# A change to a kernel

A Trainium2 kernel in Tile. Each change is traced through the code before it is run; then its result is given, and at the end why.

## The inputs

From the reference program:

~~~python
kernel_name = 'mk_adj_seq_d4_adj_128_1134f4'
~~~

The reference program's inputs, by name, type and shape:

~~~text
x: float32 [8, 2048, 128]
adj: int32 [2048, 2048]
L0_gnn_Wq: float32 [128, 128]
L0_gnn_Wk: float32 [128, 128]
L0_gnn_Wv: float32 [128, 128]
L0_gnn_Wo: float32 [128, 128]
L0_gnn_bo: float32 [128]
L0_gnn_ln1_g: float32 [128]
L0_gnn_ln1_b: float32 [128]
L0_gnn_W1: float32 [128, 256]
L0_gnn_b1: float32 [256]
L0_gnn_W2: float32 [256, 128]
L0_gnn_b2: float32 [128]
L0_gnn_ln2_g: float32 [128]
L0_gnn_ln2_b: float32 [128]
L1_gnn_Wq: float32 [128, 128]
L1_gnn_Wk: float32 [128, 128]
L1_gnn_Wv: float32 [128, 128]
L1_gnn_Wo: float32 [128, 128]
L1_gnn_bo: float32 [128]
L1_gnn_ln1_g: float32 [128]
L1_gnn_ln1_b: float32 [128]
L1_gnn_W1: float32 [128, 256]
L1_gnn_b1: float32 [256]
L1_gnn_W2: float32 [256, 128]
L1_gnn_b2: float32 [128]
L1_gnn_ln2_g: float32 [128]
L1_gnn_ln2_b: float32 [128]
L2_gnn_W: float32 [128, 128]
L2_gnn_a_src: float32 [128]
L2_gnn_a_dst: float32 [128]
L2_gnn_ln_gamma: float32 [128]
L2_gnn_ln_beta: float32 [128]
L3_gnn_W: float32 [128, 128]
L3_gnn_a_src: float32 [128]
L3_gnn_a_dst: float32 [128]
L3_gnn_ln_gamma: float32 [128]
L3_gnn_ln_beta: float32 [128]
~~~

## The kernel

This version passes the check below. Parts that the changes do not touch are left out, as marked.

~~~python
from contextlib import ExitStack
import concourse.bass as bass
import concourse.tile as tile
from concourse import mybir
from concourse.masks import make_identity
from concourse._compat import with_exitstack
F32 = mybir.dt.float32
F16 = mybir.dt.float16
BF16 = mybir.dt.bfloat16
FP8 = mybir.dt.float8e4
I32 = mybir.dt.int32
AF = mybir.ActivationFunctionType
ALU = mybir.AluOpType
AX = mybir.AxisListType
P = 128
B, N, D = 8, 2048, 128
NT = N // P
NH = 8
HD = 16
FF = 256
NEG = -1e30
CLAMP = 1e29
EPS = 1e-5
SLOPE = 0.2
NB = 8
CHUNK = 4 * NB * (D + 2)
KVB = 6
SCALED = 2
BASE, MANY, FOLD = 28, 16, 2
CAPS = [BASE + FOLD, 23, 21, 20, 19, 18, 18, 17, 16, 16, 15, 14, 14, 13, 12, 11]
EARLY = (((8, 3), (12, 2), (16, 1)), ((8, 3), (12, 1)))
ORDER = {2: ((0, 0, 12), (1, 0, 8), (0, 12, 16), (1, 8, 12)),
         4: ((0, 0, 8), (1, 0, 8), (0, 8, 16), (1, 8, 12))}
SEG = 128
BINS = 64
SUM_MIN, SUM_MAX = 1e-25, 1e30
SCORE_MAX = 80.0
def split(s, n):
    k = -(-s // n)
    return [s // k + (i < s % k) for i in range(k)]
def cut(k, end, n):
    res = []
    for m in split(end - k, n):
        res.append((k, m, False))
        k += m
    return res
def pieces(l, n):
    done, res = [0] * NT, []
    if l > 0:
        for t, k, end in ORDER[n]:
            res += [(t, *c) for c in cut(k, end, n)]
            done[t] = end
    for t in range(NT):
        chunks = cut(done[t], CAPS[t] if t > 0 else BASE, n)
        if t == 0:
            chunks.insert(l == 0, (BASE, FOLD, True))
        res += [(t, *c) for c in chunks]
    return res
@with_exitstack
def sparse_path(ctx: ExitStack, tc: tile.TileContext, ins: dict, out: bass.AP, flag: bass.AP):
    nc = tc.nc
    const = ctx.enter_context(tc.tile_pool(name="const", bufs=1))
    work = ctx.enter_context(tc.tile_pool(name="work", bufs=2))
    small = ctx.enter_context(tc.tile_pool(name="small", bufs=2))
    dram = ctx.enter_context(tc.tile_pool(name="dram", bufs=1, space=bass.MemoryType.DRAM))
    pacc = ctx.enter_context(tc.tile_pool(name="pacc", bufs=2, space=bass.MemoryType.PSUM))
    pw = ctx.enter_context(tc.tile_pool(name="pw", bufs=1, space=bass.MemoryType.PSUM))
    pm = ctx.enter_context(tc.tile_pool(name="pm", bufs=3, space=bass.MemoryType.PSUM))
    def misc():
        return pm.tile([P, 512], F32, tag="m", name="m")
    ident = const.tile([P, P], F32, name="ident")
    make_identity(nc, ident)
    ident_bf = const.tile([P, P], BF16, name="ident_bf")
    nc.vector.tensor_copy(ident_bf, ident)
    ones_bf = const.tile([P, P], BF16, name="ones_bf")
    nc.vector.memset(ones_bf, 1.0)
    center = const.tile([P, P], F32, name="center")
    nc.vector.tensor_scalar_add(center, ident, -1.0 / P)
    onesc = const.tile([P, 1], F32, name="onesc")
    nc.vector.memset(onesc, 1.0)
    half = const.tile([P, 8], F32, name="half")
    nc.vector.memset(half, -0.5)
    spread = const.tile([P, P], F32, name="spread")
# ... lines 84 to 87 left out
    merge = const.tile([P, P], F32, name="merge")
# ... lines 89 to 92 left out
    group = const.tile([P, P // MANY], F32, name="group")
# ... lines 94 to 96 left out
    eps = const.tile([P, 1], F32, name="eps")
    nc.vector.memset(eps, (EPS / D) ** 0.5)
    iota1 = const.tile([P, N], F16, name="iota1")
    nc.gpsimd.iota(iota1, [[1, N]], base=1, channel_multiplier=0, allow_small_or_imprecise_dtypes=True)
    node = const.tile([P, NT], F32, name="node")
    nc.gpsimd.iota(node, [[P, NT]], base=0, channel_multiplier=1, allow_small_or_imprecise_dtypes=True)
    bufs = [const.tile([P, CHUNK], F32, name=f"kv{i}") for i in range(KVB)]
    turn = [-1]
    def buffer():
        turn[0] += 1
        return bufs[turn[0] % KVB]
    kept = [dram.tile([P, B * P], F32, name=f"kept{t}") for t in range(NT)]
    perm = const.tile([P, NT], I32, name="perm")
    lists = const.tile([P, sum(CAPS)], I32, name="lists")
    lmask = const.tile([P, sum(CAPS)], F32, name="lmask")
    first = [sum(CAPS[:t]) for t in range(NT)]
    sorted_lists = const.tile([P, BASE + CAPS[1]], I32, name="sorted_lists")
    ranks = dram.tile([N, 1], F32, name="ranks")
    own = const.tile([P, NT, B], F32, name="own")
    score = const.tile([P, 2, NT, 2 * B], F32, name="score")
    over = const.tile([P, 2, NT], F32, name="over")
    found = dram.tile([N, N // SEG * 8], F32, name="found")
    dmin = const.tile([P, 4, NT], F32, name="dmin")
    dmax = const.tile([P, 4, NT], F32, name="dmax")
    pair = pw.tile([P, 512], F32, name="pair")
    def load(name, shape, src=None):
        t = const.tile(shape, F32, name=f"w_{name}")
        nc.scalar.dma_start(t, ins[name] if src is None else src)
        return t
    spare = [0, work.tile([P, NB * 2 * D], F32, tag="rows", name="spare", bufs=1)]
    def line(n):
        if spare[0] + n > NB * 2 * D:
            spare[:] = [0, work.tile([P, 2, 4, P], F32, tag="hT", name="spare1", bufs=1)]
            spare[1] = spare[1].rearrange("p f b c -> p (f b c)")
        spare[0] += n
        return spare[1][:1, spare[0] - n : spare[0]]
    def row(name, n):
        t = line(n)
        nc.scalar.dma_start(t, ins[name].rearrange("p a b -> p (a b)") if n > D else ins[name])
        return t
    W = {}
# ... lines 138 to 147 left out
    for l in (2, 3):
        W[l] = {
            "h": const.tile([P, D + 2], F32, name=f"w_L{l}_h"),
# ... lines 151 to 155 left out
    last_g = const.tile([P, D], F32, name="last_g")
    last_b = const.tile([P, D], F32, name="last_b")
    for t, k in ((last_g, "ln_gamma"), (last_b, "ln_beta")):
        src = ins[f"L3_gnn_{k}"]
        nc.scalar.dma_start(t, bass.AP(tensor=src.tensor, offset=src.offset, ap=[[0, P], [1, D]]))
    part = line(384)
    def parts(row, k):
        n = row.shape[-1]
        t = const.tile([P, n], BF16, name=f"parts_{k}")
        nc.vector.memset(t, 0.0)
        for i in range(3):
            h = part.bitcast(BF16)[:, :n]
            nc.vector.tensor_copy(h, row)
            nc.vector.tensor_copy(t[32 * i : 32 * i + 1, :], h)
            if i < 2:
                nc.vector.tensor_sub(row, row, h)
        return t
    def fold(w, gain, offset_col, columns):
        pr = pair
        nc.tensor.matmul(pr[:1, :columns], offset_col, w[:, :columns], start=True, stop=True)
        yield
        r = line(columns)
        nc.vector.tensor_copy(r, pr[:1, :columns])
        nc.vector.tensor_scalar_mul(w[:, :columns], w[:, :columns], gain)
        return r
    def centered(w):
        m = small.tile([P, 1], F32, tag="mean", name="mean")
        m = m[: w.shape[0], :]
        nc.vector.tensor_reduce(m, w, axis=AX.X, op=ALU.add)
        nc.vector.tensor_scalar_mul(m, m, -1.0 / D)
        nc.vector.tensor_scalar_add(w, w, m)
    def residual(gain, k):
        t = const.tile([P, P], F32, name=f"res_{k}")
        nc.vector.tensor_scalar_mul(t, center, gain)
        return t
    def prepare():
        gain = offset = offset_row = None
        for l in (0, 1):
# ... lines 194 to 208 left out
            for f in range(2):
                nc.tensor.matmul(
                    pb[:, f : f + 1], w["1"][:, f * P : (f + 1) * P], b1, start=f == 0, stop=f == 1,
                    skip_group_check=True,
                )
            yield
# ... lines 215 to 224 left out
        for l in (2, 3):
            w = W[l]
            pa = pair
            nc.tensor.matmul(pa[:, :2], w["T"], w["col"][:, 2:4], start=True, stop=True)
            yield
            nc.vector.tensor_copy(w["h"][:, D : D + 2], pa[:, :2])
            centered(w["h"][:, :D])
            w["bias"] = parts((yield from fold(w["h"], gain, offset, D + 2)), f"h{l}")
            w["res1"] = residual(gain, f"1_{l}")
            centered(offset_row)
            w["row_z"] = parts(offset_row, f"z{l}")
            gain, offset, offset_row = w["col"][:, 0:1], w["col"][:, 1:2], w["row"]
    def width(l):
        return NB * (2 * D if l < 2 else D + 2)
    tables = [dram.tile([N + (l > 1), width(l)], F32, name=f"table{l}") for l in range(4)]
    x_rows = ins["x_nodes"]
    def state_tile():
        return work.tile([P, B, P], F32, tag="xT", name="xT", bufs=3)
    def load_state(t):
        xT = state_tile()
        nc.sync.dma_start(xT.rearrange("p b n -> p (b n)"), kept[t])
        return xT
    def gather(l, index, dst):
        nc.gpsimd.indirect_dma_start(
            out=dst, out_offset=None, in_=tables[l][:, :],
            in_offset=bass.IndirectOffsetOnAxis(ap=index, axis=0),
            bounds_check=N - (l < 2), oob_is_err=False,
        )
    def transpose4(src):
        pt = misc()
        for j in range(4):
            nc.tensor.transpose(pt[:, j * P : (j + 1) * P], src[:, j, :], ident)
        return pt.rearrange("p (b c) -> p b c", c=P)
    def fetch_state(t, box):
        x = work.tile([P, B, D], F32, tag="xn", name="xs", bufs=1)
        nc.gpsimd.indirect_dma_start(
            out=x.rearrange("p b d -> p (b d)"), out_offset=None, in_=x_rows,
            in_offset=bass.IndirectOffsetOnAxis(ap=perm[:, t : t + 1], axis=0),
        )
        box["x"] = state_tile()
        for _ in range(3):
            yield
        for i in range(0, B, 4):
            pt = transpose4(x[:, i : i + 4, :])
            yield
            nc.scalar.copy(box["x"][:, i : i + 4, :], pt)
        box["ready"] = True
        yield
    def find_lists(t):
        every = work.tile([P, N // SEG * 8], F32, tag="cand", name="cand", bufs=3)
        nc.gpsimd.indirect_dma_start(
            out=every, out_offset=None, in_=found,
            in_offset=bass.IndirectOffsetOnAxis(ap=perm[:, t : t + 1], axis=0),
        )
        for _ in range(12):
# ... lines 280 to 282 left out
        top = small.tile([P, 48], F32, tag="top", name="top")
# ... lines 284 to 290 left out
        if t == 0:
            few = small.tile([P, 1], F32, tag="few", name="few", bufs=1)
# ... lines 293 to 299 left out
            own = small.tile([P, P // MANY, FOLD], F32, tag="own", name="own", bufs=1)
# ... lines 301 to 310 left out
        far = small.tile([P, 48], F32, tag="far", name="far")
# ... lines 312 to 318 left out
    def order_lists(t):
        n = (BASE, CAPS[1])[t]
        mine = lists[:, first[t] : first[t] + n]
        place = small.tile([P, BASE], F32, tag="place", name="place", bufs=1)
# ... lines 323 to 331 left out
        for _ in range(6):
            yield
        key = small.tile([P, 32], F32, tag="key", name="key", bufs=1)
# ... lines 335 to 339 left out
        top = small.tile([P, 48], F32, tag="top", name="top")
# ... lines 341 to 345 left out
        for i, b in EARLY[t]:
            late = small.tile([P, 1], F32, tag="late", name="late", bufs=1)
# ... lines 348 to 359 left out
    def folded_sums(w, box):
        columns = w.shape[-1]
        ps = misc()[:, :columns]
        for i in range(FOLD):
            nc.tensor.matmul(ps, merge, w[:, i, :], start=i == 0, stop=i == FOLD - 1)
        box["folded"] = small.tile([P, columns], F32, tag="folded", name="folded", bufs=1)
        nc.scalar.copy(box["folded"], ps)
    def reciprocal_sums(l, t, w, columns, folded):
        sums = small.tile([P, columns], F32, tag="sums", name="sums")
        n = CAPS[t] if t > 0 else BASE
        if l < 2:
            while n > 2:
                m = -(-n // 2)
                nc.vector.tensor_add(w[:, : n - m, :], w[:, : n - m, :], w[:, m:n, :])
                n = m
            nc.vector.tensor_add(sums, w[:, 0, :], w[:, 1, :])
        else:
            nc.vector.tensor_reduce(
                sums, w[:, :n, :].rearrange("p s c -> p c s"), axis=AX.X, op=ALU.add
            )
        if t == 0:
            nc.vector.tensor_add(sums, sums, folded)
        nc.vector.tensor_reduce(dmin[:, l, t : t + 1], sums, axis=AX.X, op=ALU.min)
        nc.vector.tensor_reduce(dmax[:, l, t : t + 1], sums, axis=AX.X, op=ALU.max)
        nc.vector.reciprocal(sums, sums)
        return sums
    def normed(z, dst):
        yield
        ss = small.tile([P, 4], F32, tag="ss", name="ss", bufs=3)
# ... lines 389 to 393 left out
        rs = small.tile([P, 4], F32, tag="rs", name="rs", bufs=3)
# ... lines 395 to 400 left out
    def clear_late():
        rows = rows_of(blocks[0][0])
        nc.vector.memset(rows, 0.0)
        for l in (1, 2, 3):
            for t in range(NT - 3, NT):
                for _ in range(3):
                    yield
                put_rows(l, t, rows)
    def put_rows(l, t, rows):
        nc.gpsimd.indirect_dma_start(
            out=tables[l][:, :],
            out_offset=bass.IndirectOffsetOnAxis(ap=perm[:, t : t + 1], axis=0),
            in_=rows[:, : width(l)], in_offset=None,
        )
# ... lines 415 to 460 left out
    def state_done(l, t, box):
        box["halves"] = box.get("halves", 0) + 1
        if box["halves"] == 2:
            if l < 3:
                nc.sync.dma_start(kept[t], box["x"].rearrange("p b n -> p (b n)"))
                put_rows(l + 1, t, box["rows"])
                put[l + 1] += 1
            state(l, t + 3)
    def attention_begin(l, t, box):
# ... lines 470 to 473 left out
        if t == 0:
            kind = dict(tag="q") if l == 0 else dict(tag="xn", bufs=1)
            qf = work.tile([P, NB, D], F32, name="qf", **kind)
        box["q"] = q = work.tile([P, NB, D], F32, tag="q", name="q")
        for i in range(0, NB, 4):
            pq = misc().rearrange("p (b c) -> p b c", c=D)
            if wt["bias"] is not None:
                nc.tensor.matmul(
                    pq, ones_bf, wt["bias"][:, None, :D].to_broadcast([P, 4, D]),
                    start=True, stop=False, skip_group_check=True,
                )
            for j in range(4):
                nc.tensor.matmul(
                    pq[:, j, :], xT[:, i + j, :], wt["qkv"][:, :D],
                    start=wt["bias"] is None and j == 0, stop=True, skip_group_check=True,
                )
            yield
            nc.scalar.copy(q[:, i : i + 4, :], pq)
        box["asked"] = True
        yield
        if t == 0:
            box["qf"] = qf
            for i in range(0, NB, 4):
# ... lines 497 to 500 left out
                yield
                nc.scalar.copy(qf[:, i : i + 4, :].rearrange("p b d -> p (b d)"), pq)
            yield
    def attention_chunk(l, c):
        box, t, k, ns = c["box"], c["t"], c["k"], c["ns"]
        if k == 0:
            box["acc"] = pacc.tile([P, NB // 4, 512], F32, tag="acc", name="acc")
            box["w"] = work.tile([P, max(CAPS), NB * NH], F32, tag="w", name="w")
        acc, w, q = box["acc"], box["w"], box["qf" if c["folded"] else "q"]
        kv = c["buf"].rearrange("p s (b c) -> p s b c", b=NB)
        kk = kv[:, :, :, :D]
        nc.vector.tensor_mul(kk, kk, q[:, None].to_broadcast([P, ns, NB, D]))
        yield
        sc = small.tile([P, 2, NB * NH], F32, tag="sc", name="sc", bufs=3)
        nc.vector.tensor_reduce(
            sc[:, :ns].rearrange("p s (b h) -> p (s b) h", h=NH),
            kk.rearrange("p s b (h j) -> p (s b) h j", h=NH), axis=AX.X, op=ALU.add,
        )
        for i in range(ns):
            at = first[t] + k + i
            nc.scalar.activation(
                w[:, k + i, :], sc[:, i], AF.Exp, bias=lmask[:, at : at + 1], scale=1.0
            )
        yield
        vv = kv[:, :, :, D:].rearrange("p s b (j h) -> p (s b) j h", h=NH)
        nc.vector.tensor_mul(
            vv, vv,
            w[:, k : k + ns, :].rearrange("p s (b h) -> p (s b) h", h=NH)[:, :, None, :]
            .to_broadcast([P, ns * NB, HD, NH]),
        )
        yield
        if c["folded"]:
            folded_sums(w[:, BASE:, :], box)
        for i in range(ns):
            for j in range(NB // 4):
                nc.tensor.matmul(
                    acc[:, j, :], merge if c["folded"] else ident, kv[:, i, 4 * j : 4 * j + 4, D:],
                    start=k + i == 0, stop=c["last"] and i == ns - 1,
                )
            yield
    def sums(l, t, box):
        box["r"] = reciprocal_sums(l, t, box["w"], NB * (NH if l < 2 else 1), box.get("folded"))
    def outputs(l, t, box):
        r, acc = box["r"], box["acc"]
        box["o"] = o = work.tile([P, NB, D], F32, tag="o", name="o", bufs=1)
        if l < 2:
            nc.vector.tensor_mul(
                o.rearrange("p b (j h) -> p b j h", h=NH),
                acc.rearrange("p a (b j h) -> p (a b) j h", j=HD, h=NH),
                r.rearrange("p (b h) -> p b h", h=NH)[:, :, None, :].to_broadcast([P, NB, HD, NH]),
            )
        else:
            nc.vector.tensor_mul(
                o, acc.rearrange("p a (b c) -> p (a b) c", c=D),
                r[:, :, None].to_broadcast([P, NB, D]),
            )
    def rows_of(box):
        if "rows" not in box:
            box["rows"] = work.tile([P, NB * 2 * D], F32, tag="rows", name="rows", bufs=1)
        return box["rows"]
    def attention_tail(l, t, box, i):
        wt = W[l]
        xT = box["x"]
        oT = work.tile([P, 4, P], F32, tag="oT", name="oT")
        pt = transpose4(box["o"][:, i : i + 4, :])
        yield
        nc.scalar.copy(oT, pt)
        yield
        z = misc().rearrange("p (b c) -> p b c", c=D)
        nc.tensor.matmul(
            z, ones_bf, wt["row_z"][:, None, :].to_broadcast([P, 4, D]),
            start=True, stop=False, skip_group_check=True,
        )
        for j in range(4):
            nc.tensor.matmul(
                z[:, j, :], xT[:, i + j, :], wt["res1"], start=False, stop=False,
                skip_group_check=True,
            )
            nc.tensor.matmul(
                z[:, j, :], oT[:, j, :], wt["o"], start=False, stop=True, skip_group_check=True
            )
        n1 = work.tile([P, 4, D], F32, tag="n", name="n1")
        yield from normed(z, n1)
        n1T = work.tile([P, 4, P], F32, tag="nT", name="n1T")
        pt = transpose4(n1)
        yield
        nc.scalar.copy(n1T, pt)
        yield
        hT = work.tile([P, 2, 4, P], F32, tag="hT", name="hT", bufs=1)
        for f in range(2):
# ... lines 591 to 596 left out
            nc.scalar.activation(
                hT[:, f].rearrange("p b c -> p (b c)"), ph, AF.Relu,
                bias=wt["col"][:, 4 + f : 5 + f], scale=1.0,
            )
        yield
        y = misc().rearrange("p (b c) -> p b c", c=D)
        nc.tensor.matmul(
            y, ones_bf, wt["row_y"][:, None, :].to_broadcast([P, 4, D]),
            start=True, stop=False, skip_group_check=True,
        )
        for j in range(4):
            nc.tensor.matmul(
                y[:, j, :], n1T[:, j, :], wt["res2"], start=False, stop=False,
                skip_group_check=True,
            )
# ... lines 612 to 616 left out
        n2 = work.tile([P, 4, D], F32, tag="n", name="n2")
        yield from normed(y, n2)
        pt = transpose4(n2)
# ... lines 620 to 625 left out
    def gat_chunk(l, c):
        box, t, k, ns = c["box"], c["t"], c["k"], c["ns"]
        mine = own[:, t, :]
        if c["folded"]:
            pf = misc()[:, :NB]
            nc.tensor.matmul(pf, spread, mine, start=True, stop=True)
            mine = small.tile([P, NB], F32, tag="mine", name="mine", bufs=1)
            nc.scalar.copy(mine, pf)
            yield
        if k == 0:
            box["acc"] = pacc.tile([P, NB // 4, 512], F32, tag="acc", name="acc")
            at, n = (0 if t % 2 == 0 else 512 - NB * CAPS[t]), CAPS[t]
            box["w"] = pair[:, at : at + NB * n].rearrange("p (s b) -> p s b", b=NB)
        acc, w = box["acc"], box["w"]
# ... lines 640 to 644 left out
        if c["folded"]:
            box["wf"] = small.tile([P, FOLD, NB], F32, tag="wf", name="wf", bufs=1)
            nc.vector.tensor_max(box["wf"], wa, wb)
        ws = small.tile([P, 4, SCALED], F32, tag="ws", name="ws", bufs=3)
# ... lines 649 to 675 left out
    def gat_tail(l, t, box):
        wt = W[l]
        xT = box["x"]
        if l == 2:
            ns = [work.tile([P, 4, D], F32, tag="n", name="n2") for _ in range(2)]
        else:
            n = work.tile([P, max(CAPS), NB * NH], F32, tag="w", name="n")
# ... lines 683 to 685 left out
        ss = small.tile([P, 8], F32, tag="ss", name="ss", bufs=3)
        rs = small.tile([P, 8], F32, tag="rs", name="rs", bufs=3)
# ... lines 688 to 702 left out
        def squares(h):
            for j in range(4):
                nc.scalar.activation(
                    ns[h][:, j, :], ys[h][:, j, :], AF.Square, bias=eps, scale=D**-0.5,
                    accum_out=ss[:, 4 * h + j : 4 * h + j + 1],
                )
        def scaled(h):
            for j in range(4):
                at = 4 * h + j
                nc.scalar.mul(ns[h][:, j, :], ys[h][:, j, :], rs[:, at : at + 1])
        def half_rows(h):
            scaled(h)
            yield
            pt = transpose4(ns[h])
            yield
            nc.scalar.copy(xT[:, 4 * h : 4 * h + 4, :], pt)
            yield
            yield from project(3, 4 * h, xT, rows_of(box), t)
            yield
            state_done(l, t, box)
# ... lines 723 to 729 left out
        for _ in range(3):
# ... lines 731 to 752 left out
    def start():
# ... lines 754 to 759 left out
        falling = small.tile([P, BINS], F16, tag="falling", name="falling", bufs=1)
# ... lines 761 to 764 left out
        earlier = small.tile([P, P], BF16, tag="earlier", name="earlier", bufs=1)
# ... lines 766 to 768 left out
        steps = small.tile([P, NT + 1], F32, tag="steps", name="steps", bufs=1)
# ... lines 770 to 772 left out
        def load_adj(t):
            if t < NT:
                nc.sync.dma_start(adj[t % 6], ins["adj"][t * P : (t + 1) * P, :])
        def load_x(t):
            if t < NT:
                nc.sync.dma_start(xs[t % 4], x_rows[t * P : (t + 1) * P, :])
        def turned(t):
            return xTs[t % 4].rearrange("p (b n) -> p b n", n=P)
        def turn_x(t):
            if t < 0:
                return
            xn = xs[t % 4].rearrange("p (b d) -> p b d", d=D)
            for i in range(0, B, 4):
                nc.scalar.copy(turned(t)[:, i : i + 4, :], transpose4(xn[:, i : i + 4, :]))
            load_x(t + 4)
        def first_rows(t):
            if t < 0:
                return
            xT = turned(t)
            for i in range(0, B, 4):
                for _ in project(0, i, xT, tops[t % 2], t):
                    pass
            nc.scalar.dma_start(tables[0][t * P : (t + 1) * P, :], tops[t % 2])
        none = small.tile([P, NT], F32, tag="none", name="none", bufs=1)
        left = small.tile([P, NT], F32, tag="left", name="left", bufs=1)
        same = small.tile([P, NT, BINS], BF16, tag="same", name="same", bufs=1)
        more = small.tile([P, NT, BINS], BF16, tag="more", name="more", bufs=1)
        places = pacc.tile([P, NT, BINS], F32, tag="acc", name="places")
        hb = NT // 2
        def add(lhsT, rhs, a, b):
            for i in range(0, NT, hb):
                lo, hi = max(a, i), min(b, i + hb)
                if lo < hi:
                    nc.tensor.matmul(
                        places[:, lo:hi, :], lhsT, rhs[:, None, :].to_broadcast([P, hi - lo, BINS]),
                        start=False, stop=False, skip_group_check=True,
                    )
        nil = small.tile([P, 1], F32, tag="nil", name="nil", bufs=1)
        nc.vector.memset(nil, 0.0)
        zero = small.tile([P, BINS], BF16, tag="zero", name="zero", bufs=1)
# ... lines 813 to 818 left out
        def zeros(src, dst):
            junk = work.tile([P, src.shape[-1]], BF16, tag="o", name="junk", bufs=1)
            nc.scalar.activation(junk, src, AF.Relu, bias=onesc, scale=-1.0, accum_out=dst)
        def neighbours(t):
            val = work.tile([P, max(CAPS), NB * NH], F32, tag="w", name="val")
# ... lines 824 to 829 left out
            cand = work.tile([P, N // SEG, 8], F32, tag="cand", name="cand", bufs=3)
# ... lines 831 to 835 left out
        def count(t):
            d = small.tile([P, 1], F32, tag="d", name="d")
            nc.vector.tensor_scalar_max(d, none[:, t : t + 1], float(N - BINS + 1))
            nc.vector.tensor_scalar(same[:, t], falling, d, None, op0=ALU.is_equal)
            nc.vector.tensor_scalar(more[:, t], falling, d, None, op0=ALU.is_gt)
            add(ones_bf, more[:, t], 0, NT)
            add(earlier, same[:, t], t, t + 1)
            add(ones_bf, same[:, t], t + 1, NT)
# ... lines 844 to 865 left out
        rank = small.tile([P, NT], F32, tag="rank", name="rank", bufs=1)
        nc.vector.tensor_reduce(rank, picked, axis=AX.X, op=ALU.add)
# ... lines 868 to 872 left out
        lo1 = small.tile([P, NT], F32, tag="lo1", name="lo1", bufs=1)
# ... lines 874 to 878 left out
        both = small.tile([P, NT, 2, NT], BF16, tag="both", name="both", bufs=1)
# ... lines 880 to 884 left out
        for t in range(NT):
            low = small.tile([P, P], BF16, tag="low", name="low", bufs=3)
# ... lines 887 to 891 left out
        part1 = small.tile([P, NT], F32, tag="part1", name="part1", bufs=1)
# ... lines 893 to 906 left out
    def verdict():
        ok = small.tile([P, 5], F32, tag="ok", name="ok", bufs=1)
# ... lines 909 to 925 left out
        bad = small.tile([1, 1], I32, tag="bad", name="bad", bufs=1)
        nc.vector.tensor_scalar(bad, pk[:1, :1], -1.0, float(P), op0=ALU.mult, op1=ALU.add)
        nc.sync.dma_start(flag, bad)
    threads = []
# ... lines 930 to 935 left out
        for t, k, ns, folded in pieces(l, per):
# ... lines 937 to 942 left out
    def advance(group):
        for g in list(group):
            if next(g, 0) == 0:
                group.remove(g)
# ... lines 947 to 962 left out
    def hurry():
        c = every[min(now[0], len(every) - 1)]
        return c["l"] == 2 and c["t"] == NT - 1 or c["l"] > 1 and put[c["l"]] < NT
    def slot():
        advance(threads)
        advance(tails)
        fetch()
        beat[0] += 1
        if beat[0] % 3 == 0 and hurry():
            advance(tails)
    def drain():
        while threads or tails:
            advance(threads)
            advance(tails)
    def later(n, make):
        for _ in range(n):
            yield
        yield from make()
    def tail(l, t, box):
        for _ in range(2 if l < 2 else 3 if t > NT - 4 else 5):
            yield
        outputs(l, t, box)
        if l < 2:
            tails.append(later(1, lambda: attention_tail(l, t, box, 0)))
            tails.append(later(4, lambda: attention_tail(l, t, box, 4)))
        else:
            tails.append(later(1, lambda: gat_tail(l, t, box)))
        yield
    def state(l, t):
        if t >= NT:
            l, t = l + 1, t - NT
        if l == 0:
            threads.append(fetch_state(t, blocks[l][t]))
        elif l < 4:
            blocks[l][t].update(x=load_state(t), ready=True)
    def begin(c):
        if c["l"] < 2:
            threads.append(attention_begin(c["l"], c["t"], c["box"]))
    def chunk(i):
        return every[i] if 0 <= i < len(every) else dict(l=None, k=None, last=False, folded=False)
    def go(c, times=1):
        for _ in range(times if c["l"] is not None else 0):
            next(c["run"], None)
    def layers():
# ... lines 1007 to 1010 left out
        for _ in weights:
            pass
        drain()
        threads.append(find_lists(1))
        for i in range(len(every) + 2):
            now[0] = i
            fetch()
            c2, c1, c, n1, n2 = (chunk(i + j) for j in range(-2, 3))
            if c["k"] == 0:
                l, t = c["l"], c["t"]
                if l == 0:
                    if t + 2 < NT:
                        threads.append(find_lists(t + 2))
                    if t == 0:
                        state(0, 1)
                        threads.append(later(12, lambda: state(0, 2) or iter(())))
                        threads.append(later(12, clear_late))
                    if t in (2, 6):
                        threads.append(order_lists(t // 4))
                while l < 2 and "asked" not in c["box"]:
                    slot()
            while i < len(every) and now[1] <= i:
                slot()
            if n2["k"] == 0:
                begin(n2)
            if c2["l"] in (0, 1):
                go(c2)
                if c2["last"]:
                    threads.append(tail(c2["l"], c2["t"], c2["box"]))
            if n1["l"] in (2, 3) and n1["folded"]:
                go(n1)
            if c1["l"] in (2, 3) and c1["last"]:
                sums(c1["l"], c1["t"], c1["box"])
            go(c)
            slot()
            go(c)
            slot()
            if c1["l"] in (0, 1) and c1["last"]:
                sums(c1["l"], c1["t"], c1["box"])
            go(c1, 2)
            if c1["l"] in (2, 3) and c1["last"]:
                threads.append(tail(c1["l"], c1["t"], c1["box"]))
            slot()
        verdict()
# ... lines 1055 to 1060 left out
def general_path(ctx: ExitStack, tc: tile.TileContext, ins: dict, out: bass.AP):
    nc = tc.nc
    x_in, adj = ins["x"], ins["adj"]
    B, N, D = x_in.shape
    NT = N // P
    CH = 512
    NCH = N // CH
    TPC = CH // P
    const = ctx.enter_context(tc.tile_pool(name="const", bufs=1))
    work = ctx.enter_context(tc.tile_pool(name="work", bufs=1))
    small = ctx.enter_context(tc.tile_pool(name="small", bufs=2))
    ps = ctx.enter_context(tc.tile_pool(name="ps", bufs=3, space=bass.MemoryType.PSUM))
    po = ctx.enter_context(tc.tile_pool(name="po", bufs=2, space=bass.MemoryType.PSUM))
    def big_psum():
        return ps.tile([P, 2, CH], F32, tag="s", name="s")
    ident = const.tile([P, P], F32, name="ident")
    make_identity(nc, ident)
    ident_bf = const.tile([P, P], BF16, name="ident_bf")
    nc.vector.tensor_copy(ident_bf, ident)
    ident_neg = const.tile([P, P], BF16, name="ident_neg")
    nc.vector.tensor_scalar_mul(ident_neg, ident, NEG)
    sel = const.tile([P, 4, 32], F32, name="sel")
    for j in range(4):
        nc.vector.tensor_copy(
            sel[:, j, :], ident[:, 32 * j + HD : 32 * j + HD + 1].to_broadcast([P, 32])
        )
    one_col = const.tile([P, 1], F32, name="one_col")
    nc.vector.tensor_reduce(
        one_col, ident.rearrange("p (j r) -> p r j", r=32)[:, HD, :], axis=AX.X, op=ALU.add
    )
    one_row = const.tile([P, 256], F32, name="one_row")
    nc.vector.memset(one_row, 0.0)
    nc.vector.memset(one_row.rearrange("p (h r) -> p h r", r=32)[:, :, HD : HD + 1], 1.0)
    ones1 = const.tile([1, P], F32, name="ones1")
    nc.vector.memset(ones1, 1.0)
    half = const.tile([P, NT], F32, name="half")
    nc.vector.memset(half, -0.5)
    def load_x(b):
        xt = work.tile([P, NT, D], F32, tag="x", name=f"x{b}", bufs=2)
        nc.sync.dma_start(xt, x_in[b].rearrange("(t p) d -> p t d", p=P))
        return xt
    x_next = load_x(0)
    def bcast(name):
        t = const.tile([P, D], F32, name=name)
        src = ins[name]
        nc.gpsimd.dma_start(
            t, bass.AP(tensor=src.tensor, offset=src.offset, ap=[[0, P], [1, D]])
        )
        return t
    def attn_weights(l):
        w = {}
        for k in ("Wq", "Wk", "Wv"):
            t = const.tile([P, 256], F32, name=f"L{l}_{k}")
# ... lines 1114 to 1119 left out
        wo = const.tile([P, 2, D], F32, name=f"L{l}_Wo")
# ... lines 1121 to 1128 left out
        FF = ins[f"L{l}_gnn_W1"].shape[1]
        w["W1"] = const.tile([P, FF], F32, name=f"L{l}_W1")
        nc.gpsimd.dma_start(w["W1"], ins[f"L{l}_gnn_W1"])
        w["W2"] = const.tile([P, FF // P, D], F32, name=f"L{l}_W2")
# ... lines 1133 to 1135 left out
        w["b1"] = const.tile([P, FF // P], F32, name=f"L{l}_b1")
# ... lines 1137 to 1140 left out
        w["b2"] = const.tile([1, D], F32, name=f"L{l}_b2")
# ... lines 1142 to 1145 left out
    def gat_weights(l):
        w = {"W": const.tile([P, D], F32, name=f"L{l}_W")}
        nc.gpsimd.dma_start(w["W"], ins[f"L{l}_gnn_W"])
        w["a"] = const.tile([P, 2], F32, name=f"L{l}_a")
        for i, k in enumerate(("a_src", "a_dst")):
            nc.gpsimd.dma_start(w["a"][:, i : i + 1], ins[f"L{l}_gnn_{k}"][:, None])
        for k in ("ln_gamma", "ln_beta"):
            w[k] = bcast(f"L{l}_gnn_{k}")
        return w
    W = {0: attn_weights(0), 1: attn_weights(1), 2: gat_weights(2), 3: gat_weights(3)}
    mask_n = const.tile([P, NT, N], FP8, name="mask_n")
    mask_t = const.tile([P, NT, N], FP8, name="mask_t")
    for t in range(NT):
        a = work.tile([P, 2, 1024], I32, tag="qt" if t % 2 else "kt", name="adj_i")
        nc.sync.dma_start(a, adj[t * P : (t + 1) * P, :].rearrange("p (a b) -> p a b", a=2))
        m = work.tile([P, N], BF16, tag="p", name="mask_bf", bufs=6)
# ... lines 1162 to 1165 left out
        pt = ps.tile([P, NT, P], BF16, tag="s", name="mask_tp")
# ... lines 1167 to 1171 left out
    def layer_norm(xc, k, g, b):
        st = small.tile([P, k, 6], F32, tag="st", name="st")
        mv = small.tile([P, k, 2], F32, tag="mv", name="mv")
# ... lines 1175 to 1177 left out
        rs = small.tile([P, k], F32, tag="rs", name="rs")
# ... lines 1179 to 1187 left out
    def transposed(x):
        xT = work.tile([P, N], F32, tag="xT", name="xT")
        for q in range(2):
            pt = big_psum().rearrange("p a b -> p (a b)")
            for i in range(8):
                nc.tensor.transpose(pt[:, i * P : (i + 1) * P], x[:, 8 * q + i, :], ident)
            nc.any.tensor_copy(xT[:, q * 1024 : (q + 1) * 1024], pt)
        return xT
    def attention(x, w):
        xT = transposed(x)
        qT = work.tile([P, 2, N], F32, tag="qt", name="qT")
        kT = work.tile([P, 2, N], F32, tag="kt", name="kT")
        v = work.tile([P, NT, 256], F32, tag="v", name="v")
# ... lines 1201 to 1240 left out
        pm = work.tile([P, NT, NH, NCH], F32, tag="pm", name="pm")
# ... lines 1242 to 1250 left out
        nm = small.tile([P, NT, NH], F32, tag="nm", name="nm", bufs=1)
        nc.vector.tensor_reduce(nm, pm, axis=AX.X, op=ALU.max, negate=True)
        for g in range(2):
            aug = work.tile([P, NT, 4, 32], F32, tag="xT", name="aug")
# ... lines 1255 to 1267 left out
        def tail(c, oT):
            rec = work.tile([P, 2, CH], F32, tag="rec", name="rec")
            pb = big_psum()
            for g in range(2):
                nc.tensor.matmul(
                    pb[:, g, :], sel.rearrange("p a b -> p (a b)"), oT[:, g, :],
                    start=True, stop=True,
                )
            nc.vector.reciprocal(rec, pb)
            nc.vector.tensor_mul(oT, oT, rec)
            yield
            xc = x[:, c * TPC : (c + 1) * TPC, :]
            pz = po.tile([P, TPC, D], F32, tag="o", name="pz")
            for i in range(TPC):
                for g in range(2):
                    nc.tensor.matmul(
                        pz[:, i, :], oT[:, g, i * P : (i + 1) * P], w["Wo"][:, g, :],
                        start=g == 0, stop=g == 1,
                    )
            nc.vector.tensor_add(xc, xc, pz)
            layer_norm(xc, TPC, w["ln1_g"], w["ln1_b"])
            yield
            pt = po.tile([P, CH], F32, tag="o", name="pt")
            for i in range(TPC):
                nc.tensor.transpose(pt[:, i * P : (i + 1) * P], xc[:, i, :], ident)
            x1T = work.tile([P, CH], F32, tag="x1T", name="x1T")
            nc.vector.tensor_copy(x1T, pt)
            yield
            ph = big_psum()
            hT = work.tile([P, 2, CH], F32, tag="hT", name="hT")
            for f in range(2):
                nc.tensor.matmul(
                    ph[:, f, :], w["W1"][:, f * P : (f + 1) * P], x1T, start=True, stop=True
                )
                nc.vector.tensor_scalar(
                    hT[:, f, :], ph[:, f, :], w["b1"][:, f : f + 1], 0.0,
                    op0=ALU.add, op1=ALU.max,
                )
            yield
            py = po.tile([P, TPC, D], F32, tag="o", name="py")
            for i in range(TPC):
                for f in range(2):
                    nc.tensor.matmul(
                        py[:, i, :], hT[:, f, i * P : (i + 1) * P], w["W2"][:, f, :],
                        start=f == 0, stop=False,
                    )
                nc.tensor.matmul(py[:, i, :], ones1, w["b2"], start=False, stop=True)
            nc.vector.tensor_add(xc, xc, py)
            layer_norm(xc, TPC, w["ln2_g"], w["ln2_b"])
        def times_v(acc, g, mt, pr):
            for j in range(4):
                nc.tensor.matmul(
                    acc[32 * j : 32 * j + 32, :],
                    v[:, mt, g * P + 32 * j : g * P + 32 * j + 32], pr[j // 2][:, j % 2, :],
                    start=mt == 0, stop=mt == NT - 1, tile_position=(0, 32 * j),
                )
        ending = None
        late = None
        for c in range(NCH):
            oT = work.tile([P, 2, CH], F32, tag="oT", name="oT", bufs=2)
            for g in range(2):
                acc = po.tile([P, CH], F32, tag="o", name="acc")
                for mt in range(NT):
                    tiles = scores(kT, qT, mt * P, c * CH, g, mask_t[:, mt, c * CH : (c + 1) * CH])
                    pr = []
                    for i in range(2):
                        e = work.tile([P, 2, CH], F32, tag="p", name="e", bufs=6)
# ... lines 1335 to 1348 left out
        for _ in ending:
            pass
    def gat(x, w):
        xT = transposed(x)
        pair = work.tile([P, 2, N], F32, tag="qt", name="hT_row")
        rows = work.tile([P, 2, N], F32, tag="kt", name="rows")
        h = work.tile([P, NT, D + 1], F32, tag="v", name="h")
# ... lines 1356 to 1373 left out
        s = small.tile([P, 2, NT], F32, tag="s_col", name="s_col")
        pp = po.tile([P, NT, 2], F32, tag="o", name="ps_col")
# ... lines 1376 to 1379 left out
        nc.vector.tensor_copy(s.rearrange("p a t -> p t a"), pp)
        def as_row(dst, col):
            for q in range(2):
                pr = big_psum().rearrange("p a b -> p (a b)")
                for i in range(8):
                    t = 8 * q + i
                    nc.tensor.transpose(
                        pr[:, i * P : (i + 1) * P], col[:, t : t + 1].to_broadcast([P, P]), ident
                    )
                nc.any.tensor_copy(dst[:, q * 1024 : (q + 1) * 1024], pr)
        as_row(row_s, s[:, 1, :])
        mj = small.tile([P, NT, 2], F32, tag="mj", name="mj", bufs=1)
        for t in range(NT):
            for q in range(2):
                sl = slice(q * 1024, (q + 1) * 1024)
                z = work.tile([P, 1024], F32, tag="p", name="z", bufs=6)
# ... lines 1396 to 1399 left out
        m = small.tile([P, NT], F32, tag="m", name="m", bufs=1)
        nc.vector.tensor_reduce(m, mj, axis=AX.X, op=ALU.max)
        nc.vector.tensor_scalar_max(m, m, -CLAMP)
        nc.vector.tensor_add(m, m, s[:, 0, :])
        lm = small.tile([P, NT], F32, tag="lm", name="lm", bufs=1)
        nc.vector.scalar_tensor_tensor(lm, m, SLOPE, m, op0=ALU.mult, op1=ALU.max)
        ca = small.tile([P, NT], F32, tag="ca", name="ca", bufs=1)
        nc.vector.tensor_sub(ca, s[:, 0, :], lm)
        cb = small.tile([P, NT], F32, tag="cb", name="cb", bufs=1)
# ... lines 1409 to 1413 left out
        s02 = small.tile([P, NT], F32, tag="s02", name="s02")
        nc.vector.tensor_scalar_mul(s02, s[:, 1, :], SLOPE)
        HW = 1024
        for q in range(N // HW):
            sl = slice(q * HW, (q + 1) * HW)
            acc = [big_psum().rearrange("p a (b c) -> p a b c", b=2) for _ in range(2)]
            for mt in range(NT):
                e = work.tile([P, HW], F32, tag="p", name="eb", bufs=6)
# ... lines 1422 to 1431 left out
                for i in range(HW // P):
                    a = acc[i // 4]
                    nc.tensor.matmul(
                        a[:, i % 4 // 2, i % 2, : D + 1], e[:, i * P : (i + 1) * P], h[:, mt, :],
                        start=mt == 0 and i % 2 == 0, stop=mt == NT - 1, skip_group_check=True,
                    )
            for k in range(2):
                a = acc[k].rearrange("p a b c -> p (a b) c")
                r = small.tile([P, 4], F32, tag="r", name="r")
                nc.vector.tensor_scalar_max(r, a[:, :, D], 1e-30)
                nc.vector.reciprocal(r, r)
                t0 = q * (HW // P) + 4 * k
                for i in range(4):
                    nc.vector.scalar_tensor_tensor(
                        x[:, t0 + i, :], a[:, i, :D], r[:, i : i + 1], x[:, t0 + i, :],
                        op0=ALU.mult, op1=ALU.add,
                    )
                layer_norm(x[:, t0 : t0 + 4, :], 4, w["ln_gamma"], w["ln_beta"])
# ... lines 1450 to 1459 left out
_ATTN = ("Wq", "Wk", "Wv", "Wo", "bo", "ln1_g", "ln1_b", "W1", "b1", "W2", "b2", "ln2_g", "ln2_b")
_GAT = ("W", "a_src", "a_dst", "ln_gamma", "ln_beta")
_INS = (
# ... lines 1463 to 1466 left out
def layouts(inputs):
    import numpy as np
    a = {k: np.asarray(v) for k, v in inputs.items()}
    more = {"x_nodes": a["x"].transpose(1, 0, 2).reshape(N, B * D)}
    for l in (0, 1):
        w = {k: a[f"L{l}_gnn_{k}"] for k in _ATTN}
        def heads_last(m):
            return m.reshape(D, NH, HD).transpose(0, 2, 1).reshape(D, D)
        more[f"L{l}_qkv"] = np.concatenate([w["Wq"], w["Wk"], heads_last(w["Wv"])], axis=1)
        more[f"L{l}_o"] = w["Wo"].reshape(NH, HD, D).transpose(1, 0, 2).reshape(D, D)
        more[f"L{l}_w2"] = w["W2"].reshape(2, P, D).transpose(1, 0, 2)
        more[f"L{l}_col"] = np.stack(
            [w["ln1_g"], w["ln1_b"], w["ln2_g"], w["ln2_b"], w["b1"][:P], w["b1"][P:]], axis=1
        )
        more[f"L{l}_row"] = np.stack([w["bo"], w["b2"], w["ln1_b"], w["ln2_b"]])[None]
    for l in (2, 3):
        w = {k: a[f"L{l}_gnn_{k}"] for k in _GAT}
        more[f"L{l}_wt"] = w["W"].T
        more[f"L{l}_col"] = np.stack([w["ln_gamma"], w["ln_beta"], w["a_dst"], w["a_src"]], axis=1)
        more[f"L{l}_row"] = w["ln_beta"][None]
    return {k: np.ascontiguousarray(v) for k, v in more.items()}
def kernel(**inputs):
    import numpy as np
    import concourse.bacc as bacc
    from concourse.bass_utils import run_bass_kernel_spmd
    nc = bacc.Bacc("TRN2", target_bir_lowering=False, num_devices=1)
    arrays, aps = {}, {}
    laid = {k: np.ascontiguousarray(inputs[k]) for k in _INS} | layouts(inputs)
    for name, a in laid.items():
        arrays[f"in_{name}_dram"] = a
        aps[name] = nc.dram_tensor(
            f"in_{name}_dram", a.shape, mybir.dt.from_np(a.dtype), kind="ExternalInput"
        ).ap()
    out = nc.dram_tensor("out_dram", [N, B * D], F32, kind="ExternalOutput").ap()
    with tile.TileContext(nc) as tc:
        with tc.tile_pool(name="flag", bufs=1, space=bass.MemoryType.DRAM) as fp:
            flag = fp.tile([1, 1], I32, name="flag")
# ... lines 1504 to 1508 left out
    got = r.results[0]["out_dram"]
    return np.ascontiguousarray(got.reshape(N, B, D).transpose(1, 0, 2))
~~~

## The check

Each version is built for the chip and then run in the instruction-level simulator with its race detector on. The run must end, and the outputs must be finite and agree with the reference within bounds. A version can fail by a data race, a semaphore race, a deadlock, NaN or inf, wrong values, a read of memory that it has not written, or a refusal by the build. The simulator fills memory that was never written with NaN and refuses most reads of bytes that still belong to an earlier tile. Tile gives a tile its slot at its first write; tiles of one tag take their slots in the order in which the code first writes them, while other ready work may be reordered; a deadlock over slots is found when the kernel is built.

## Change 1, to the kernel above

~~~diff
--- before.py
+++ after.py
@@ -250,6 +250,10 @@
             in_offset=bass.IndirectOffsetOnAxis(ap=index, axis=0),
             bounds_check=N - (l < 2), oob_is_err=False,
         )
+    def turn_into(dst, src, start):
+        nc.tensor.matmul(
+            dst, src, ident, start=start, stop=True, is_transpose=True, skip_group_check=True
+        )
     def transpose4(src):
         pt = misc()
         for j in range(4):
@@ -504,22 +508,27 @@
     def attention_chunk(l, c):
         box, t, k, ns = c["box"], c["t"], c["k"], c["ns"]
         if k == 0:
-            box["acc"] = pacc.tile([P, NB // 4, 512], F32, tag="acc", name="acc")
+            box["acc"] = pacc.tile([P, NB, P], F32, tag="acc", name="acc")
             box["w"] = work.tile([P, max(CAPS), NB * NH], F32, tag="w", name="w")
         acc, w, q = box["acc"], box["w"], box["qf" if c["folded"] else "q"]
         kv = c["buf"].rearrange("p s (b c) -> p s b c", b=NB)
         kk = kv[:, :, :, :D]
         nc.vector.tensor_mul(kk, kk, q[:, None].to_broadcast([P, ns, NB, D]))
         yield
-        sc = small.tile([P, 2, NB * NH], F32, tag="sc", name="sc", bufs=3)
-        nc.vector.tensor_reduce(
-            sc[:, :ns].rearrange("p s (b h) -> p (s b) h", h=NH),
-            kk.rearrange("p s b (h j) -> p (s b) h j", h=NH), axis=AX.X, op=ALU.add,
-        )
+        width = D
+        for _ in range(2 - k // 2 % 2):
+            width //= 2
+            nc.vector.tensor_add(kk[:, :, :, :width], kk[:, :, :, :width], kk[:, :, :, width : 2 * width])
+        sc = pair[:, : ns * NB * NH].rearrange("p (s b h) -> p s b h", b=NB, h=NH)
+        for j in range(0, width, NH):
+            nc.tensor.matmul(
+                sc, ident, kk[:, :, :, j : j + NH], start=j == 0, stop=j + NH == width
+            )
         for i in range(ns):
             at = first[t] + k + i
             nc.scalar.activation(
-                w[:, k + i, :], sc[:, i], AF.Exp, bias=lmask[:, at : at + 1], scale=1.0
+                w[:, k + i, :], sc[:, i].rearrange("p b h -> p (b h)"), AF.Exp,
+                bias=lmask[:, at : at + 1], scale=1.0,
             )
         yield
         vv = kv[:, :, :, D:].rearrange("p s b (j h) -> p (s b) j h", h=NH)
@@ -532,11 +541,14 @@
         if c["folded"]:
             folded_sums(w[:, BASE:, :], box)
         for i in range(ns):
-            for j in range(NB // 4):
-                nc.tensor.matmul(
-                    acc[:, j, :], merge if c["folded"] else ident, kv[:, i, 4 * j : 4 * j + 4, D:],
-                    start=k + i == 0, stop=c["last"] and i == ns - 1,
-                )
+            for b in range(NB):
+                if c["folded"]:
+                    nc.tensor.matmul(
+                        acc[:, b, :], kv[:, i, b, D:], merge, start=False, stop=True,
+                        skip_group_check=True,
+                    )
+                else:
+                    turn_into(acc[:, b, :], kv[:, i, b, D:], k + i == 0 and b % 4 == 0)
             yield
     def sums(l, t, box):
         box["r"] = reciprocal_sums(l, t, box["w"], NB * (NH if l < 2 else 1), box.get("folded"))
@@ -544,16 +556,25 @@
         r, acc = box["r"], box["acc"]
         box["o"] = o = work.tile([P, NB, D], F32, tag="o", name="o", bufs=1)
         if l < 2:
-            nc.vector.tensor_mul(
-                o.rearrange("p b (j h) -> p b j h", h=NH),
-                acc.rearrange("p a (b j h) -> p (a b) j h", j=HD, h=NH),
-                r.rearrange("p (b h) -> p b h", h=NH)[:, :, None, :].to_broadcast([P, NB, HD, NH]),
-            )
+            for i in range(0, NB, 4):
+                nc.vector.tensor_mul(o[:, i : i + 4, :], acc[:, i : i + 4, :], box["scale"][:, i : i + 4, :])
         else:
             nc.vector.tensor_mul(
                 o, acc.rearrange("p a (b c) -> p (a b) c", c=D),
                 r[:, :, None].to_broadcast([P, NB, D]),
             )
+    def scales(box):
+        box["scale"] = scale = work.tile([P, NB, P], F32, tag="oT", name="scale", bufs=1)
+        r = box["r"].rearrange("p (b h) -> p b h", h=NH)
+        nc.scalar.copy(
+            scale.rearrange("p b (j h) -> p b j h", h=NH),
+            r[:, :, None, :].to_broadcast([P, NB, HD, NH]),
+        )
+        yield
+        for i in range(0, NB, 4):
+            pt = transpose4(scale[:, i : i + 4, :])
+            yield
+            nc.scalar.copy(scale[:, i : i + 4, :], pt)
     def rows_of(box):
         if "rows" not in box:
             box["rows"] = work.tile([P, NB * 2 * D], F32, tag="rows", name="rows", bufs=1)
@@ -561,11 +582,7 @@
     def attention_tail(l, t, box, i):
         wt = W[l]
         xT = box["x"]
-        oT = work.tile([P, 4, P], F32, tag="oT", name="oT")
-        pt = transpose4(box["o"][:, i : i + 4, :])
-        yield
-        nc.scalar.copy(oT, pt)
-        yield
+        oT = box["o"][:, i : i + 4, :]
         z = misc().rearrange("p (b c) -> p b c", c=D)
         nc.tensor.matmul(
             z, ones_bf, wt["row_z"][:, None, :].to_broadcast([P, 4, D]),
@@ -1047,6 +1064,7 @@
             slot()
             if c1["l"] in (0, 1) and c1["last"]:
                 sums(c1["l"], c1["t"], c1["box"])
+                threads.append(scales(c1["box"]))
             go(c1, 2)
             if c1["l"] in (2, 3) and c1["last"]:
                 threads.append(tail(c1["l"], c1["t"], c1["box"]))
@@ -1472,7 +1490,7 @@
         w = {k: a[f"L{l}_gnn_{k}"] for k in _ATTN}
         def heads_last(m):
             return m.reshape(D, NH, HD).transpose(0, 2, 1).reshape(D, D)
-        more[f"L{l}_qkv"] = np.concatenate([w["Wq"], w["Wk"], heads_last(w["Wv"])], axis=1)
+        more[f"L{l}_qkv"] = np.concatenate([heads_last(w[k]) for k in ("Wq", "Wk", "Wv")], axis=1)
         more[f"L{l}_o"] = w["Wo"].reshape(NH, HD, D).transpose(1, 0, 2).reshape(D, D)
         more[f"L{l}_w2"] = w["W2"].reshape(2, P, D).transpose(1, 0, 2)
         more[f"L{l}_col"] = np.stack(
~~~

### Trace

1. Hunks, in order.
 - `turn_into` is new: a PE transpose, F32 to F32, with a chosen `start`.
 - `attention_chunk`: `acc` is reshaped to `[P, NB, P]` under the same tag. Scores move from a DVE reduce into SBUF tag `sc` to one or two in-place DVE adds, then ident matmuls into PSUM tile `pair`. The `AF.Exp` input becomes PSUM.
 - Value accumulation: the operands are exchanged, so `acc` holds [feature, node].
 - `outputs`: two multiplies by `box["scale"]`.
 - `scales` is new: tag `oT`, `bufs=1`, plus two `misc` tiles.
 - `attention_tail`: the local transpose and two yields go; `oT` is a view of `box["o"]`.
 - `layers`: appends `scales`.
 - `layouts`: Wq and Wk become heads-last too.

2. Shapes of `acc`. 8 × 128 × 4 = 4096 bytes, which is two banks, as the former 2 × 512 × 4 was. b = 0..3 lie in the first bank and b = 4..7 in the second. Each write is 128 columns inside one bank.

3. Does the accumulation start correctly? At k=0, i=0, b=0 has `start` true and clears the first bank's bits. b=1..3 have `start` false, find clear bits and overwrite. b=4 clears the second bank, and b=5..7 overwrite. At i=1 and all later k every `start` is false, so the data is added. PE matmuls complete in program order, so the clear at b=0 comes before b=1.

4. Can a transpose accumulate at all? The Trainium skill's PSUM page says that a transpose of 1- or 2-byte elements never accumulates and clears the bits. Here `kv`, `ident` and `acc` are all F32. The same page records that an fp32 transpose did set its bits, so the exception does not name this case. It does not state the fp32 add outright. This remains a real risk, though nothing printed turns it into a fault.

5. The folded chunk. The old result was merge.T @ V; the new one has lhsT = V and rhs = `merge`, giving V.T @ merge, its transpose. Here its `start=False` needs an earlier start in each bank of `acc`. In layer 0 the folded piece is inserted at index 1, after k=0. In layer 1 `insert(0)` acts on the remaining chunks only, and `ORDER[2]` has already issued `(0, 0, 12)` and `(0, 12, 16)` before it. So k=0 always comes first.

6. Scores, by numbers. With heads last, feature index is j*8+h. The first add at width 64 joins index c with c+64, hence the same h. The second, at width 32, does likewise. For k=0, `2 - 0` gives two adds and width 32, so j = 0,8,16,24 and four matmuls. For k=2, one add and width 64 give eight matmuls. For k=12 there are two adds; odd k also yields 1 or 2. Each matmul takes `kk[:, :, :, j:j+8]`, shape [P, ns, 8, 8], into `sc` of that shape. All sixteen j are summed for each h. Output and first input of the add are the identical pattern; the second input is disjoint. The local `width` hides the function `width(l)`, but no printed line of `attention_chunk` calls that function.

7. Does the weight order agree elsewhere? Q and K are both produced from `qkv` columns in the same new order, and the dot product per head needs only that. V was already heads-last. `qf` spreads nodes, not features. Lines inside `prepare` and `project` are left out; the verdict does not guess at them.

8. Is `pair` free? It is one bank. The printed `fold` uses it within `prepare`, and `for _ in weights: pass` finishes that before the chunk loop. In layers 2 and 3 `gat_chunk` places weights in it, at column 0 for even t. The last layer 1 chunk issues its score matmuls and exps in its own iteration, before the first layer 2 chunk. No score matmul follows. Clearing bits leaves data unchanged in any case. Between successive chunks, PE writes and ScalarE reads of one tile are ordered by Tile, bank-wide. The group is opened at j=0 and closed at the last j with no other group on that bank between.

9. Could the identity matmul spread NaN or inf across partitions where the reduce did not? Gathers skip out-of-bounds rows, so stale K may be multiplied by q. A NaN score already gave a NaN `w`, and then V through `ident` spread it. Hence the preceding version needed NaN-free K. Overflow would need many consecutive skipped uses of a buffer; a buffer returns only each sixth chunk, and a block of 11 to 30 slots returns to it a few times. Finite stale values multiplied by zero add nothing. This access is safe by that count, though the gather lines in `fetch` are left out.

10. Is `box["scale"]` ready when `outputs` reads it? At iteration i, with c1 last, `sums` runs and `scales` is appended. The final `slot()` writes `scale` from `r`. At iteration i+1 the same chunk is c2 and `tail` is appended behind `scales`. Next slot: `scales` makes the first transposes and `tail` yields. Second slot: first copy and second transposes; `tail` yields again. Third slot: `scales` makes the last copy, then `tail` calls `outputs`. `advance` walks the list in append order, so extra `slot()` calls keep this relation. The margin is zero, but it holds on every path.

11. Values in `scale`. It is first [node, b, (j h)] with r[b, h] repeated over j, then transposed to [(j h), node]. That matches `acc`. The multiply has one PSUM input and one SBUF input, legal for VectorE. The broadcast copy has three free dims on ScalarE and leaves no element unwritten.

12. Slots. `scale` takes 4096 bytes with one buffer, against two of 2048 before: no printed growth. Whether left-out lines of `start` use tag `oT` cannot be seen. Tag `o` keeps `bufs=1`; its readers were transposes in each tail's first step and are now the z matmuls in that same step, so it is held no longer in code order. The preceding block's `outputs` precedes the next `scales`, since blocks end several chunks apart: t=15 has 11 entries, six chunks.

13. Deadlock over `misc`? Three slots; `scales` adds two uses per block. Their readers are ScalarE copies into an already held `scale`, needing no later `misc` tile. The tails' relative offset stays 3, since both halves lose the same two yields. No cycle is found.

14. `attention_tail`: `oT[:, j, :]` is [(j h), node] as lhsT, and `wt["o"]` rows follow (HD, NH). The product is the former one.

15. Weighing. No fault follows from the printed lines. The riskiest new access is the fp32 transpose accumulating with `start=False`; it is supported by all-F32 operands and by `k + i == 0 and b % 4 == 0`, which starts each bank once. The next is the zero-margin read of `box["scale"]`, closed by `advance` walking in append order. The forecast is that the version should pass, with the remaining doubt on that accumulation and on hidden tag uses.

Verdict before the run: it passes the check (chance of passing: 77 in 100).

### Result

The version passed the check. It also gave the right result on a Trainium2 chip.

## Why change 1 passed

A near version deadlocked:

~~~text
DeadlockException: Deadlock detected!
Tile m_11293 (needed by I-11298, InstMatmult from kernel.py::449) is waiting for a slot of tag 'm' (without tag= or offset=, a tile's tag is its name) of pool 'pm' (bufs=3); all of that tag's slots are held by m_11280, m_11285, m_11291.
If the tiles on a line above must be live at the same time, raise bufs= for their tag or give some of them another tag.
  line 1519, in kernel: with tile.TileContext(nc) as tc:
~~~

From that version to this one:

~~~diff
--- before.py
+++ after.py
@@ -572,8 +572,8 @@
         )
         yield
-        pts = [transpose4(scale[:, i : i + 4, :]) for i in range(0, NB, 4)]
-        yield
-        for i, pt in enumerate(pts):
-            nc.scalar.copy(scale[:, 4 * i : 4 * i + 4, :], pt)
+        for i in range(0, NB, 4):
+            pt = transpose4(scale[:, i : i + 4, :])
+            yield
+            nc.scalar.copy(scale[:, i : i + 4, :], pt)
     def rows_of(box):
         if "rows" not in box:
~~~

The version holds if no request for a `misc()` tile finds all three slots of tag `m` held by tiles whose release is blocked behind that request. The easiest break is in `scales`. Its loop asks for one `pt` through `transpose4`, yields, then issues the `nc.scalar.copy` that reads it, and only afterwards asks for the second. So `scales` carries at most one `m` tile across a yield. Other threads and tails also carry such tiles across yields, for example `z` into `normed`.

The near version built `pts` from two `transpose4` calls, yielded, and copied both afterwards. That puts two of the three slots across one yield, leaving one for everything interleaved there. Tile reported m_11293, needed by I-11298, waiting while m_11280, m_11285 and m_11291 held all slots. The waiter did not come from `scales`: line 449 lies in the left-out lines between `put_rows` and `state_done`, while the matmuls of `scales` are issued in `transpose4`. Which holders came from `scales` is not printed; likely two of them did. The rule comes from the message and the statement on slots: tiles of one tag take slots in code order, and no tile may need one while every holder's release stays blocked behind it. The differing lines request the second tile only after the first tile's copy is issued, and put a yield of its own before the second copy.

The other large risk, fp32 transposes accumulating with `start=False`, is covered by all-F32 operands together with one start per bank, `k + i == 0 and b % 4 == 0`. The simulator and the chip run both gave the right result.

The trace in hindsight. Step 13 reached the right place: three slots, `pt` tiles read by copies into a `scale` already held. It did not count tiles live across a yield, which is one in this `scales` and two in the near version, so its "No cycle is found" was thin. It also left out that each of the two tails loses one `misc` tile, which offsets the two added. Step 4 left open whether an fp32 transpose adds; the right result on the chip settles that for this code. Step 9 rested on an estimate about stale finite values and on left-out `fetch` lines. Step 12 left uses of tag `oT` in `start` unseen; the successful build settles space. Step 10's slot count recounts correctly.

To carry over. When a change adds PSUM tiles of a shared tag inside interleaved generators, count how many each generator holds across a yield, add those of the other threads, and compare with `bufs`; where that is too many, issue each tile's reader before requesting the next, raise `bufs`, or give some of them another tag.
